# A change to a kernel

A Trainium2 kernel in Tile for eight cores. Each change is traced through the code before it is run; then its result is given, and at the end why.

## The inputs

From the reference program:

~~~python
kernel_name = 'mk_xattn_ffn_d1_seqx_r8_830582'
~~~

The reference program's inputs, by name, type and shape, before any split over the cores:

~~~text
x: bfloat16 [128, 64, 128]
ctx_1024: bfloat16 [128, 64, 128]
L0_xattn_Wq: bfloat16 [128, 128]
L0_xattn_bq: bfloat16 [128]
L0_xattn_Wk: bfloat16 [128, 128]
L0_xattn_bk: bfloat16 [128]
L0_xattn_Wv: bfloat16 [128, 128]
L0_xattn_bv: bfloat16 [128]
L0_xattn_Wo: bfloat16 [128, 128]
L0_xattn_bo: bfloat16 [128]
L0_ffn_weight: bfloat16 [128, 128]
L0_ffn_bias: bfloat16 [128]
L0_ffn_so_conv_w: bfloat16 [32, 4]
L0_ffn_so_conv_b: bfloat16 [32]
L0_ffn_so_gamma: bfloat16 [32]
L0_ffn_so_beta: bfloat16 [32]
L0_ffn_so_lin_w: bfloat16 [128, 32]
L0_ffn_so_lin_b: bfloat16 [128]
L0_ffn_si_conv_w: bfloat16 [32, 4]
L0_ffn_si_conv_b: bfloat16 [32]
L0_ffn_si_gamma: bfloat16 [32]
L0_ffn_si_beta: bfloat16 [32]
L0_ffn_si_lin_w: bfloat16 [128, 32]
L0_ffn_si_lin_b: bfloat16 [128]
~~~

## The kernel

This version passes the check below.

~~~python
import ml_dtypes
import numpy as np
from concourse import mybir
F32 = mybir.dt.float32
BF16 = mybir.dt.bfloat16
ACTF = mybir.ActivationFunctionType
ALU = mybir.AluOpType
AX = mybir.AxisListType
EPS = 1e-5
NEG = -3.0e38
def input_shard_spec():
    return {
        "x": (("core_a", "core_b", "hbm"), None, None),
        "ctx_1024": (("core_a", "core_b", "hbm"), None, None),
    }
def _const_bf16():
    ident = np.eye(128, dtype=np.float32)
    ones_row = np.zeros((128, 128), np.float32)
    ones_row[0] = 1.0
    return np.concatenate([ident, ones_row], axis=1).astype(ml_dtypes.bfloat16)
def _const_f32():
    d = np.arange(128)
    mq = ((d[:, None] // 8) % 4 == np.arange(4)[None, :]).astype(np.float32)
    mb = (d[:, None] // 64 == np.arange(2)[None, :]).astype(np.float32)
    mbr = ((d[:, None] // 32) % 2 == np.arange(2)[None, :]).astype(np.float32)
    m4 = (d[:, None] // 4 == np.arange(32)[None, :]).astype(np.float32)
    return np.concatenate([mq, mb, mbr, m4], axis=1)
def _const_late():
    d = np.arange(128)
    fold = (d[:, None] % 64 == d[None, :] % 64).astype(np.float32) / 16.0
    ident = np.eye(128, dtype=np.float32)
    one = np.ones((128, 128), np.float32)
    epsr = np.tile(np.array([[0.0, EPS / 8.0]], np.float32), (128, 8))
    return np.concatenate([fold, ident, one, epsr], axis=1)
def kernel(tc, ins, outs):
    nc = tc.nc
    x, ctx, out = ins["x"], ins["ctx_1024"], outs[0]
    groups = [list(range(8))]
    d_cb = nc.inline_tensor(_const_bf16(), name="d_cb")
    d_cf = nc.inline_tensor(_const_f32(), name="d_cf")
    d_cl = nc.inline_tensor(_const_late(), name="d_cl")
    PE = nc.tensor
    isq = 1.0 / float(np.sqrt(np.float32(8.0)))
    def row(n):
        return ins[n].rearrange("(o d) -> o d", o=1)
    with (
        tc.sbuf_pool(name="w", bufs=1) as wp,
        tc.sbuf_pool(name="big", bufs=1) as bp,
        tc.sbuf_pool(name="work", bufs=3) as kp,
        tc.psum_pool(name="ps", bufs=2) as pp,
    ):
        x_sb = bp.tile([128, 4, 2, 128], BF16, name="x_sb")
        c_sb = bp.tile([128, 8, 128], BF16, name="c_sb")
        cb = wp.tile([128, 256], BF16, name="cb")
        cf = wp.tile([128, 40], F32, name="cf")
        cl = wp.tile([128, 400], F32, name="cl")
        wq = [wp.tile([128, 128], BF16, name="w_" + n) for n in "qkvo"]
        wff = wp.tile([128, 128], BF16, name="wff")
        lin = wp.tile([128, 2, 2, 32], BF16, name="lin")
        rowsA = wp.tile([3, 128], BF16, name="rowsA")
        rowsB = wp.tile([4, 128], BF16, name="rowsB")
        lrow = wp.tile([1, 512], BF16, name="lrow")
        every = wp.tile([128, 8, 2], F32, name="every")
        gath = bp.tile([128, 4, 8, 256], BF16, name="gath")
        xv = x.rearrange("(G b) (p tt) d -> G (b p) tt d", G=4, tt=2).rearrange("G p tt d -> p G tt d")
        cv = ctx.rearrange("(T b) k d -> T (b k) d", b=2).rearrange("T p d -> p T d")
        nc.scalar.dma_start(out=cb[:], in_=d_cb[:, :])
        nc.sync.dma_start(out=x_sb[:, 0:2, :, :], in_=xv[:, 0:2, :, :])
        nc.sync.dma_start(out=x_sb[:, 2:4, :, :], in_=xv[:, 2:4, :, :])
        nc.scalar.dma_start(out=c_sb[:, 0:4, :], in_=cv[:, 0:4, :])
        nc.sync.dma_start(out=wq[1][:], in_=ins["L0_xattn_Wk"][:, :])
        nc.sync.dma_start(out=wq[0][:], in_=ins["L0_xattn_Wq"][:, :])
        nc.sync.dma_start(out=cf[:], in_=d_cf[:, :])
        nc.sync.dma_start(out=wq[2][:], in_=ins["L0_xattn_Wv"][:, :])
        g = nc.gpsimd
        for i, n in enumerate(["bq", "bk", "bv"]):
            g.dma_start(out=rowsA[i : i + 1, :], in_=row("L0_xattn_" + n))
        nc.sync.dma_start(out=c_sb[:, 4:8, :], in_=cv[:, 4:8, :])
        nc.sync.dma_start(out=wq[3][:], in_=ins["L0_xattn_Wo"][:, :])
        for i, n in enumerate(["so", "si"]):
            g.dma_start(out=rowsB[0:1, i * 32 : i * 32 + 32], in_=row(f"L0_ffn_{n}_gamma"))
            g.dma_start(out=rowsB[1:2, i * 32 : i * 32 + 32], in_=row(f"L0_ffn_{n}_beta"))
            g.dma_start(out=rowsB[2 + i : 3 + i, :], in_=ins[f"L0_ffn_{n}_conv_w"].rearrange("(o g) f -> o (g f)", o=1))
        nc.sync.dma_start(out=lrow[:, 384:512], in_=row("L0_xattn_bo"))
        nc.sync.dma_start(out=cl[:], in_=d_cl[:, :])
        nc.sync.dma_start(out=wff[:], in_=ins["L0_ffn_weight"][:, :])
        for i, n in enumerate(["so", "si"]):
            nc.sync.dma_start(out=lin[:, 0, i, :], in_=ins[f"L0_ffn_{n}_lin_w"][:, :])
            nc.sync.dma_start(out=lrow[:, i * 128 : i * 128 + 128], in_=row(f"L0_ffn_{n}_lin_b"))
        nc.sync.dma_start(out=lrow[:, 256:384], in_=row("L0_ffn_bias"))
        ident, ones1 = cb[:, 0:128], cb[0:1, 128:256]
        c_mq, c_mb, c_mbr, c_m4 = cf[:, 0:4], cf[:, 4:6], cf[:, 6:8], cf[:, 8:40]
        c_fold, c_idf, c_one1, c_eps = cl[:, 0:128], cl[:, 128:256], cl[0:1, 256:384], cl[0:1, 384:400]
        ET = mybir.EngineType
        with (
            tc.collective(replica_groups=groups, shared_outs=[every[:], gath[:]], sems=5) as cc,
            tc.manual_schedule(engines={ET.PE, ET.DVE, ET.Activation, ET.Pool}),
        ):
            V, A, P = nc.vector, nc.scalar, nc.gpsimd
            A.preload_act_table(ACTF.Sqrt)
            warm = wp.tile([128, 128], BF16, name="warm")
            V.memset(warm[:], 0.0)
            wm_ps = pp.tile([128, 128], F32, name="wm_ps", tag="av")
            def spin(n):
                for _ in range(n):
                    PE.matmul(wm_ps[:], warm[:], warm[:], start=True, stop=True)
            spin(26)
            epsc = wp.tile([128, 1], F32, name="epsc")
            V.memset(epsc[:], EPS)
            half = wp.tile([128, 4], F32, name="half")
            V.memset(half[:], -0.5)
            st1 = bp.tile([128, 8, 6], F32, name="st1")
            mv1 = bp.tile([128, 8, 2], F32, name="mv1")
            rs1 = bp.tile([128, 8], F32, name="rs1")
            ve1 = bp.tile([128, 4], F32, name="ve1")
            xn1 = bp.tile([128, 8, 128], BF16, name="xn1")
            x8 = x_sb[:].rearrange("p a b d -> p (a b) d")
            wT = wp.tile([128, 4, 128], BF16, name="wT")
            ctxT = bp.tile([128, 8, 128], BF16, name="ctxT")
            kT = bp.tile([128, 1024], BF16, name="kT")
            vall = bp.tile([128, 8, 16, 2, 9], BF16, name="vall")
            xnT = bp.tile([128, 8, 128], BF16, name="xnT")
            qT = bp.tile([128, 1024], BF16, name="qT")
            qbd = bp.tile([128, 4, 1024], BF16, name="qbd")
            colsA = wp.tile([128, 3], F32, name="colsA")
            def stats1(r):
                for i in r:
                    V.bn_stats(st1[:, i, :], x8[:, i, :])
            def aggr1(r):
                for i in r:
                    V.bn_aggr(mv1[:, i, :], st1[:, i, :])
            def apply1(r):
                for i in r:
                    V.tensor_scalar(xn1[:, i, :], x8[:, i, :], mv1[:, i, 0:1], rs1[:, i : i + 1], ALU.subtract, ALU.mult)
            def wtr(i):
                t = pp.tile([128, 128], BF16, name="wT_ps", tag="mm")
                PE.transpose(t[:], wq[i][:], ident)
                return lambda: A.copy(wT[:, i, :], t[:])
            def ctx_tr(hf):
                t = pp.tile([128, 4, 128], BF16, name="t_ps", tag="sc", bufs=3)
                for i in range(4):
                    PE.transpose(t[:, i, :], c_sb[:, hf * 4 + i, :], ident)
                d = ctxT[:, hf * 4 : hf * 4 + 4, :]
                return (lambda: A.copy(d, t[:])) if hf == 0 else (lambda: V.tensor_copy(d, t[:]))
            def x_tr(hf):
                t = pp.tile([128, 4, 128], BF16, name="xt_ps", tag="mm")
                for i in range(4):
                    PE.transpose(t[:, i, :], xn1[:, hf * 4 + i, :], ident)
                return lambda: V.tensor_copy(xnT[:, hf * 4 : hf * 4 + 4, :], t[:])
            def k_proj(hf):
                t = pp.tile([128, 512], F32, name="k_ps", tag="sc", bufs=3)
                PE.matmul(t[:], wT[:, 1, :], ctxT[:, hf * 4 : hf * 4 + 4, :], start=True, stop=True)
                return lambda: A.activation(kT[:, hf * 512 : hf * 512 + 512], t[:], ACTF.Identity, bias=colsA[:, 1:2])
            def v_proj(hf):
                t = pp.tile([128, 4, 128], F32, name="v_ps", tag="mm")
                for i in range(4):
                    PE.matmul(t[:, i, :], ctxT[:, hf * 4 + i, :], wT[:, 2, :], start=True, stop=True)
                src = t[:].rearrange("p t (h e) -> p t h e", e=8)
                d = vall[:, hf * 4 : hf * 4 + 4, :, :, :]
                return (
                    lambda: A.activation(d[:, :, :, 0, 0:8], src, ACTF.Copy, scale=c_mb[:, 0:1]),
                    lambda: V.tensor_scalar(d[:, :, :, 1, 0:8], src, c_mb[:, 1:2], None, ALU.mult),
                )
            def q_proj(G, n):
                t = pp.tile([128, 256 * n], F32, name="q_ps", tag="sc", bufs=3)
                for i in range(n):
                    PE.matmul(
                        t[:, i * 256 : i * 256 + 256], wT[:, 0, :],
                        xnT[:, (G + i) * 2 : (G + i) * 2 + 2, :].rearrange("d t p -> d p t"), start=True, stop=True)
                cs = slice(G * 256, (G + n) * 256)
                def ev():
                    if G == 0:
                        V.tensor_scalar(qT[:, cs], t[:], colsA[:, 0:1], None, ALU.add)
                    else:
                        A.activation(qT[:, cs], t[:], ACTF.Identity, bias=colsA[:, 0:1])
                def mask():
                    for j in range(4):
                        V.tensor_scalar(qbd[:, j, cs], qT[:, cs], c_mq[:, j : j + 1], None, ALU.mult)
                return ev, mask
            oT = bp.tile([128, 4, 256], BF16, name="oT")
            xb = bp.tile([128, 4, 2, 128], F32, name="xb")
            x1 = bp.tile([128, 4, 2, 128], F32, name="x1")
            fx = bp.tile([128, 4, 2, 2, 128], BF16, name="fx")
            xn2T = bp.tile([128, 4, 2, 128], BF16, name="xn2T")
            xc_ps = pp.tile([128, 512], F32, name="xc_ps", tag="xc", bufs=1)
            bst = bp.tile([128, 2, 6], F32, name="bst")
            cmat = wp.tile([128, 2, 32], BF16, name="cmat")
            S = {}
            def scores(G, pair):
                for gq in pair:
                    S["sc", G, gq] = pp.tile([128, 512], F32, name="sc", tag="sc", bufs=3)
                for T2 in range(2):
                    for gq in pair:
                        for b2 in range(2):
                            c0 = G * 256 + T2 * 128 + b2 * 64
                            pr = slice(gq * 32, gq * 32 + 32)
                            PE.matmul(
                                S["sc", G, gq][b2 * 64 : b2 * 64 + 64, T2 * 256 : T2 * 256 + 256],
                                kT[pr, c0 : c0 + 64], qbd[pr, :, c0 : c0 + 64],
                                start=True, stop=True, tile_position=(gq * 32, b2 * 64))
            def ex(G, gq):
                pt = kp.tile([128, 2, 4, 64], BF16, name="pt", tag="pt", bufs=6)
                A.activation(pt[:].rearrange("p b c d -> p (b c d)"), S["sc", G, gq][:], ACTF.Exp, scale=isq)
                S["pt", G, gq] = pt
            def avmm(G, pair):
                if pair == QA:
                    S["av", G] = pp.tile([128, 2, 2, 8, 9], F32, name="av", tag="av")
                for T2 in range(2):
                    for j in range(4):
                        for gq in pair:
                            h2, hp = gq // 2, (gq % 2) * 4 + j
                            PE.matmul(
                                S["av", G][h2 * 64 : h2 * 64 + 64, T2, :, hp, :], S["pt", G, gq][:, T2, j, :],
                                vall[:, G * 2 + T2, gq * 4 + j, :, :], start=True, stop=True,
                                tile_position=(0, h2 * 64))
            QA, QB = (0, 2), (1, 3)
            def norm_o(G):
                rl = kp.tile([128, 32], F32, name="rl", tag="rl")
                o = kp.tile([128, 2, 2, 8, 8], BF16, name="o", tag="o")
                avv = S["av", G][:].rearrange("p a b c e -> p (a b c) e")
                V.reciprocal(rl[:], avv[:, :, 8])
                V.tensor_tensor(
                    o[:].rearrange("p a b c e -> p (a b c) e"), avv[:, :, 0:8],
                    rl[:].unsqueeze(2).broadcast_to([128, 32, 8]), ALU.mult)
                S["o", G] = o
            def otr(G):
                oT_ps = pp.tile([128, 256], F32, name="oT_ps", tag="mm")
                for T2 in range(2):
                    for b2 in range(2):
                        for h2 in range(2):
                            c0 = T2 * 128 + b2 * 64
                            PE.matmul(
                                oT_ps[h2 * 64 : h2 * 64 + 64, c0 : c0 + 64],
                                S["o", G][:, T2, b2, :, :].rearrange("p a b -> p (a b)"),
                                ident[:, h2 * 64 : h2 * 64 + 64], start=True, stop=True, tile_position=(0, h2 * 64))
                return lambda: A.copy(oT[:, G, :], oT_ps[:])
            def wo(G):
                t = pp.tile([128, 2, 128], F32, name="wo_ps", tag="mm")
                for tt in range(2):
                    PE.matmul(
                        t[:, tt, :], oT[:, G, :].rearrange("p (a b) -> p a b", b=2)[:, :, tt], wT[:, 3, :],
                        start=True, stop=True)
                return lambda: V.tensor_tensor(x1[:, G, :, :], t[:], xb[:, G, :, :], ALU.add)
            def ln2a(G):
                st = kp.tile([128, 2, 6], F32, name="st2", tag="st2")
                mv = kp.tile([128, 2, 2], F32, name="mv2", tag="mv2")
                ve = kp.tile([128, 2], F32, name="ve2", tag="ve2")
                rs = kp.tile([128, 2], F32, name="rs2", tag="rs2")
                for i in range(2):
                    V.bn_stats(st[:, i, :], x1[:, G, i, :])
                for i in range(2):
                    V.bn_aggr(mv[:, i, :], st[:, i, :])
                V.tensor_scalar(ve[:], mv[:, :, 1], EPS, None, ALU.add)
                P.tensor_tensor(rs[:], ve[:], half[:, 0:2], ALU.pow)
                S["ln2", G] = mv, rs
            def ln2b(G):
                mv, rs = S["ln2", G]
                for i in range(2):
                    V.tensor_scalar(
                        fx[:, G, i, 1, :], x1[:, G, i, :], mv[:, i, 0:1], rs[:, i : i + 1], ALU.subtract, ALU.mult)
            def x2tr(G):
                t = pp.tile([128, 2, 128], BF16, name="x2t_ps", tag="mm")
                for tt in range(2):
                    PE.transpose(t[:, tt, :], fx[:, G, tt, 1, :], ident)
                return lambda: A.copy(xn2T[:, G, :, :], t[:])
            def conv(G):
                hf = G // 2
                hs = slice(hf * 64, hf * 64 + 64)
                cs = slice((G % 2) * 256, (G % 2) * 256 + 256)
                PE.matmul(
                    xc_ps[hs, cs], cmat[:].rearrange("p a b -> p (a b)"),
                    xn2T[:, G, :, :].rearrange("p a b -> p (a b)"), start=True, stop=True, tile_position=(0, hf * 64))
                return lambda: V.bn_stats(bst[hs, G % 2, :], xc_ps[hs, cs])
            stats1(range(0, 4))
            aggr1(range(0, 4))
            A.activation(rs1[:, 0:4], mv1[:, 0:4, 1], ACTF.Sqrt, bias=epsc[:])
            ev_c0 = ctx_tr(0)
            ev_c0()
            stats1(range(4, 6))
            V.reciprocal(rs1[:, 0:4], rs1[:, 0:4])
            e1 = wtr(1)
            e1()
            e0 = wtr(0)
            e0()
            spin(6)
            apply1(range(0, 4))
            ca_ps = pp.tile([128, 3], BF16, name="ca_ps", tag="mm")
            PE.transpose(ca_ps[:], rowsA[:], ident[0:3, 0:3])
            V.tensor_copy(colsA[:], ca_ps[:])
            ev_k0 = k_proj(0)
            ev_k0()
            A.preload_act_table(ACTF.Exp)
            ev_x0 = x_tr(0)
            ev_x0()
            spin(4)
            ev_q0, mask0 = q_proj(0, 1)
            ev_q1, mask1 = q_proj(1, 1)
            stats1(range(6, 8))
            aggr1(range(4, 8))
            V.tensor_scalar(ve1[:], mv1[:, 4:8, 1], EPS, None, ALU.add)
            P.tensor_tensor(rs1[:, 4:8], ve1[:], half[:], ALU.pow)
            for b2 in range(2):
                P.tensor_copy(
                    vall[:, :, :, b2, 8].rearrange("p a b -> p (a b)"), c_mb[:, b2 : b2 + 1].broadcast_to([128, 128]))
            ev_q0()
            e2 = wtr(2)
            e2()
            mask0()
            spin(6)
            va, vb = v_proj(0)
            va()
            scores(0, QA)
            ex(0, 0)
            vb()
            ev_q1()
            scores(0, (1,))
            ex(0, 2)
            mask1()
            ex(0, 1)
            scores(0, (3,))
            apply1(range(4, 8))
            e3 = wtr(3)
            ex(0, 3)
            e3()
            avmm(0, QA)
            ev_x1 = x_tr(1)
            ev_x1()
            scores(1, QA)
            ex(1, 0)
            ev_c1 = ctx_tr(1)
            ev_c1()
            avmm(0, QB)
            norm_o(0)
            ev_q2, mask2 = q_proj(2, 2)
            ex(1, 2)
            ev_q2()
            ot0 = otr(0)
            ot0()
            bvb = wp.tile([128, 128], BF16, name="bvb")
            V.tensor_copy(bvb[:], colsA[:, 2:3].broadcast_to([128, 128]))
            mask2()
            bo_ps = pp.tile([128, 128], F32, name="bo_ps", tag="mm")
            PE.matmul(bo_ps[:], ones1, lrow[:, 384:512], start=True, stop=False)
            PE.matmul(bo_ps[:], bvb[:], wT[:, 3, :], start=False, stop=True)
            bo2 = wp.tile([128, 128], F32, name="bo2")
            V.tensor_copy(bo2[:], bo_ps[:])
            for G in range(4):
                P.tensor_tensor(
                    xb[:, G, :, :], x_sb[:, G, :, :], bo2[:].unsqueeze(1).broadcast_to([128, 2, 128]), ALU.add)
            scores(1, QB)
            ev_k1 = k_proj(1)
            ex(1, 1)
            ev_k1()
            ex(1, 3)
            avmm(1, QA)
            va, vb = v_proj(1)
            va()
            vb()
            scores(2, QA)
            x1f = wo(0)
            x1f()
            ln2a(0)
            ex(2, 0)
            avmm(1, QB)
            norm_o(1)
            ex(2, 2)
            V.tensor_copy(rowsB[0:2, 64:128], rowsB[0:2, 0:64])
            cb_ps = pp.tile([128, 4], BF16, name="cb_ps", tag="mm")
            PE.transpose(cb_ps[:], rowsB[:], ident[0:4, 0:4])
            colsB = wp.tile([128, 4], F32, name="colsB")
            V.tensor_copy(colsB[:], cb_ps[:])
            for br in range(2):
                V.tensor_scalar(cmat[:, br, :], c_m4, colsB[:, 2 + br : 3 + br], None, ALU.mult)
            scores(2, QB)
            ot1 = otr(1)
            ex(2, 1)
            ot1()
            ln2b(0)
            ex(2, 3)
            x1f = wo(1)
            avmm(2, QA)
            x2e = x2tr(0)
            x2e()
            x1f()
            ln2a(1)
            scores(3, QA)
            ex(3, 0)
            cv0 = conv(0)
            avmm(2, QB)
            cv0()
            norm_o(2)
            ex(3, 2)
            scores(3, QB)
            ot2 = otr(2)
            ln2b(1)
            ex(3, 1)
            ot2()
            ex(3, 3)
            x1f = wo(2)
            avmm(3, QA)
            x2e = x2tr(1)
            x2e()
            x1f()
            ln2a(2)
            cv1 = conv(1)
            avmm(3, QB)
            cv1()
            norm_o(3)
            ot3 = otr(3)
            ot3()
            ln2b(2)
            x1f = wo(3)
            x2e = x2tr(2)
            x2e()
            x1f()
            ln2a(3)
            cv2 = conv(2)
            cv2()
            ln2b(3)
            x2e = x2tr(3)
            x2e()
            cv3 = conv(3)
            cv3()
            bmv = kp.tile([128, 2], F32, name="bmv", tag="bmv")
            V.bn_aggr(bmv[:], bst[:].rearrange("p a b -> p (a b)"))
            pay = wp.tile([128, 2], F32, name="pay")
            A.mul(pay[:, 0:1], bmv[:, 0:1], -1.0)
            V.scalar_tensor_tensor(pay[:, 1:2], bmv[:, 0:1], bmv[:, 0:1], bmv[:, 1:2], ALU.mult, ALU.add)
            inc = cc.remote_dma_broadcast_einops(every[:], pay[:], remote_sem=cc.sems[4], repeat="R p f -> S p R f")
            cc.wait_inc(cc.sems[4], inc, acquire=[every[:]])
            A.preload_act_table(ACTF.Gelu)
            P.tensor_copy(lin[:, 1, :, :], lin[:, 0, :, :])
            lt_ps = pp.tile([128, 128], BF16, name="lt_ps", tag="mm")
            PE.transpose(lt_ps[:], lin[:].rearrange("c a b g -> c (a b g)"), ident)
            LIN = wp.tile([128, 2, 128], BF16, name="LIN")
            for br in range(2):
                V.tensor_scalar(LIN[:, br, :], lt_ps[:], c_mbr[:, br : br + 1], None, ALU.mult)
            for G in range(4):
                fu_ps = pp.tile([128, 2, 128], F32, name="fu_ps", tag="sc", bufs=3)
                for tt in range(2):
                    PE.matmul(fu_ps[:, tt, :], xn2T[:, G, tt, :], wff[:], start=True, stop=True)
                V.tensor_copy(fx[:, G, :, 0, :], fu_ps[:])
            s_ps = pp.tile([128, 8, 2], F32, name="s_ps", tag="av")
            s2 = s_ps[:].rearrange("p a b -> p (a b)")
            PE.matmul(s2, c_one1, c_eps, start=True, stop=False)
            PE.matmul(s2, c_fold, every[:].rearrange("p a b -> p (a b)"), start=False, stop=True)
            sm = kp.tile([128, 2], F32, name="sm", tag="sm")
            V.tensor_reduce(sm[:], s_ps[:].rearrange("p r s -> p s r"), axis=AX.X, op=ALU.add)
            vv = kp.tile([128, 1], F32, name="vv", tag="vv")
            V.scalar_tensor_tensor(vv[:], sm[:, 0:1], sm[:, 0:1], sm[:, 1:2], ALU.mult, ALU.subtract)
            V.tensor_scalar(vv[:], vv[:], -1.0, EPS, ALU.mult, ALU.max)
            rstd = kp.tile([128, 1], F32, name="rstd", tag="rstd")
            P.tensor_tensor(rstd[:], vv[:], half[:, 0:1], ALU.pow)
            scl = kp.tile([128, 1], F32, name="scl", tag="scl")
            V.tensor_tensor(scl[:], rstd[:], colsB[:, 0:1], ALU.mult)
            shf = kp.tile([128, 1], F32, name="shf", tag="shf")
            V.scalar_tensor_tensor(shf[:], scl[:], sm[:, 0:1], colsB[:, 1:2], ALU.mult, ALU.add)
            xa = bp.tile([128, 512], BF16, name="xa")
            for cs in (slice(0, 128), slice(128, 512)):
                A.activation(xa[:, cs], xc_ps[:, cs], ACTF.Gelu, bias=shf[:], scale=scl[:])
            y = bp.tile([128, 4, 2, 128], BF16, name="y")
            ov = out.rearrange("(R G b) (p t) d -> G (b p) R (t d)", R=8, G=4, t=2)
            lgs = bp.tile([128, 8, 2, 128], F32, name="lgs")
            mx = bp.tile([128, 8, 2, 32], F32, name="mx")
            nm = bp.tile([128, 8, 2], F32, name="nm")
            ll = bp.tile([128, 8, 2], F32, name="ll")
            rl = bp.tile([128, 8, 2], F32, name="rl8")
            T = {}
            def logits(t):
                hf = t // 4
                c0 = (t % 4) * 128
                lg = pp.tile([128, 256], F32, name="lg", tag="sc", bufs=3)
                PE.matmul(lg[:], ones1, lrow[:, 0:256], start=True, stop=False)
                PE.matmul(
                    lg[:], xa[hf * 64 : hf * 64 + 64, c0 : c0 + 128],
                    LIN[hf * 64 : hf * 64 + 64, :, :].rearrange("p a b -> p (a b)"),
                    start=False, stop=True, tile_position=(hf * 64, 0))
                d = lgs[:, t, :, :].rearrange("p a b -> p (a b)")
                return (lambda: V.tensor_copy(d, lg[:])) if t == 0 else (lambda: A.copy(d, lg[:]))
            def vmax(t, r):
                for br in (1, 0):
                    V.max(mx[:, t, br, r * 8 : r * 8 + 8], lgs[:, t, br, :] if r == 0 else T["wk", t, br][:])
            def vrep(t, r):
                for br in (1, 0):
                    if r == 0:
                        T["wk", t, br] = kp.tile([128, 128], F32, name="wk", tag="wk", bufs=4)
                    wk = T["wk", t, br]
                    V.match_replace(
                        wk[:], mx[:, t, br, r * 8 : r * 8 + 8], lgs[:, t, br, :] if r == 0 else wk[:], NEG)
            def exps(t):
                A.mul(nm[:, t, :], mx[:, t, :, 0], -1.0)
                e = kp.tile([128, 2, 128], F32, name="e", tag="e")
                for br in (1, 0):
                    A.activation(
                        e[:, br, :], lgs[:, t, br, :], ACTF.Exp, bias=nm[:, t, br : br + 1],
                        accum_out=ll[:, t, br : br + 1])
                T["e", t] = e
            def efm(t):
                ef = kp.tile([128, 2, 128], F32, name="ef", tag="ef")
                P.tensor_tensor(ef[:], T["e", t][:], fx[:, t // 2, t % 2, :, :], ALU.mult)
                T["ef", t] = ef
            def diag(t):
                dg = kp.tile([128, 2, 128], BF16, name="dg", tag="dg")
                for br in (1, 0):
                    A.mul(dg[:, br, :], ident, rl[:, t, br : br + 1])
                T["dg", t] = dg
            def gate_pool(t):
                gm = kp.tile([128, 2, 128], BF16, name="gm", tag="gm")
                mk = kp.tile([128, 2, 128], F32, name="mk", tag="mk")
                for br in (1, 0):
                    P.tensor_scalar(mk[:, br, :], lgs[:, t, br, :], mx[:, t, br, 31:32], None, ALU.is_ge)
                P.tensor_tensor(gm[:], mk[:], T["ef", t][:], ALU.mult)
                T["gm", t] = gm
            def gate_dve(t):
                gm = kp.tile([128, 2, 128], BF16, name="gm", tag="gm")
                for br in (1, 0):
                    V.scalar_tensor_tensor(
                        gm[:, br, :], lgs[:, t, br, :], mx[:, t, br, 31:32], T["ef", t][:, br, :], ALU.is_ge, ALU.mult)
                T["gm", t] = gm
            def fin(t):
                G, tt = t // 2, t % 2
                gm, dg = T["gm", t], T["dg", t]
                y_ps = pp.tile([128, 128], F32, name="y_ps", tag="mm")
                xt_ps = pp.tile([128, 128], F32, name="xst_ps", tag="av")
                PE.matmul(y_ps[:], c_idf, x1[:, G, tt, :], start=True, stop=False)
                PE.matmul(y_ps[:], ones1, lrow[:, 256:384], start=False, stop=False)
                PE.matmul(xt_ps[:], gm[:, 1, :], dg[:, 1, :], start=True, stop=True)
                PE.matmul(y_ps[:], dg[:, 0, :], gm[:, 0, :], start=False, stop=False)
                xsT = kp.tile([128, 128], BF16, name="xsT", tag="xsT")
                A.copy(xsT[:], xt_ps[:])
                PE.matmul(y_ps[:], xsT[:], wff[:], start=False, stop=True)
                return lambda: A.copy(y[:, G, tt, :], y_ps[:])
            def send(G):
                inc = cc.remote_dma_broadcast_einops(
                    gath[:, G, :, :], y[:, G, :, :].rearrange("p a b -> p (a b)"), remote_sem=cc.sems[G],
                    repeat="R p f -> S p R f")
                cc.wait_inc(cc.sems[G], inc, acquire=[gath[:, G, :, :]])
                nc.sync.dma_start(out=ov[G], in_=gath[:, G, :, :])
            cp0 = logits(0)
            cp0()
            cp1 = logits(1)
            cp1()
            A.preload_act_table(ACTF.Exp)
            for t in range(8):
                vmax(t, 0)
                exps(t)
                vrep(t, 0)
                vmax(t, 1)
                if t + 2 < 8:
                    logits(t + 2)()
                if t > 0:
                    gate_pool(t - 1)
                    yev = fin(t - 1)
                efm(t)
                vrep(t, 1)
                vmax(t, 2)
                vrep(t, 2)
                V.reciprocal(rl[:, t, :], ll[:, t, :])
                diag(t)
                if t > 0:
                    yev()
                    if t % 2 == 0:
                        send(t // 2 - 1)
                vmax(t, 3)
            gate_dve(7)
            fin(7)()
            send(3)
~~~

## The check

Each version is built for the chip and then run in the instruction-level simulator with its race detector on. The run must end, and the outputs must be finite and agree with the reference within bounds. A version can fail by a data race, a semaphore race, a deadlock, NaN or inf, wrong values, a read of memory that it has not written, or a refusal by the build. The simulator fills memory that was never written with NaN and refuses most reads of bytes that still belong to an earlier tile. Tile gives a tile its slot at its first write; tiles of one tag take their slots in the order in which the code first writes them, while other ready work may be reordered; a deadlock over slots is found when the kernel is built.

## Change 1, to the kernel above

~~~diff
--- before.py
+++ after.py
@@ -61,12 +61,16 @@
         rowsB = wp.tile([4, 128], BF16, name="rowsB")
         lrow = wp.tile([1, 512], BF16, name="lrow")
         every = wp.tile([128, 8, 2], F32, name="every")
-        gath = bp.tile([128, 4, 8, 256], BF16, name="gath")
+        gath = bp.tile([128, 3, 8, 256], BF16, name="gath")
+        gath3 = bp.tile([64, 2, 8, 256], BF16, name="gath3")
         xv = x.rearrange("(G b) (p tt) d -> G (b p) tt d", G=4, tt=2).rearrange("G p tt d -> p G tt d")
         cv = ctx.rearrange("(T b) k d -> T (b k) d", b=2).rearrange("T p d -> p T d")
         nc.scalar.dma_start(out=cb[:], in_=d_cb[:, :])
         nc.sync.dma_start(out=x_sb[:, 0:2, :, :], in_=xv[:, 0:2, :, :])
-        nc.sync.dma_start(out=x_sb[:, 2:4, :, :], in_=xv[:, 2:4, :, :])
+        nc.sync.dma_start(out=x_sb[:, 2, :, :], in_=xv[:, 2, :, :])
+        nc.sync.dma_start(
+            out=x_sb[:, 3, :, :],
+            in_=x.rearrange("(G b) s d -> G (b s) d", G=4)[3].rearrange("(tt p) d -> p tt d", tt=2))
         nc.scalar.dma_start(out=c_sb[:, 0:4, :], in_=cv[:, 0:4, :])
         nc.sync.dma_start(out=wq[1][:], in_=ins["L0_xattn_Wk"][:, :])
         nc.sync.dma_start(out=wq[0][:], in_=ins["L0_xattn_Wq"][:, :])
@@ -93,7 +97,7 @@
         c_fold, c_idf, c_one1, c_eps = cl[:, 0:128], cl[:, 128:256], cl[0:1, 256:384], cl[0:1, 384:400]
         ET = mybir.EngineType
         with (
-            tc.collective(replica_groups=groups, shared_outs=[every[:], gath[:]], sems=5) as cc,
+            tc.collective(replica_groups=groups, shared_outs=[every[:], gath[:], gath3[:]], sems=6) as cc,
             tc.manual_schedule(engines={ET.PE, ET.DVE, ET.Activation, ET.Pool}),
         ):
             V, A, P = nc.vector, nc.scalar, nc.gpsimd
@@ -123,6 +127,9 @@
             qT = bp.tile([128, 1024], BF16, name="qT")
             qbd = bp.tile([128, 4, 1024], BF16, name="qbd")
             colsA = wp.tile([128, 3], F32, name="colsA")
+            for b2 in range(2):
+                P.tensor_copy(
+                    vall[:, :, :, b2, 8].rearrange("p a b -> p (a b)"), c_mb[:, b2 : b2 + 1].broadcast_to([128, 128]))
             def stats1(r):
                 for i in r:
                     V.bn_stats(st1[:, i, :], x8[:, i, :])
@@ -135,9 +142,9 @@
             def wtr(i):
                 t = pp.tile([128, 128], BF16, name="wT_ps", tag="mm")
                 PE.transpose(t[:], wq[i][:], ident)
-                return lambda: A.copy(wT[:, i, :], t[:])
+                return lambda f=A.copy: f(wT[:, i, :], t[:])
             def ctx_tr(hf):
-                t = pp.tile([128, 4, 128], BF16, name="t_ps", tag="sc", bufs=3)
+                t = pp.tile([128, 4, 128], BF16, name="t_ps", tag="mm")
                 for i in range(4):
                     PE.transpose(t[:, i, :], c_sb[:, hf * 4 + i, :], ident)
                 d = ctxT[:, hf * 4 : hf * 4 + 4, :]
@@ -148,7 +155,7 @@
                     PE.transpose(t[:, i, :], xn1[:, hf * 4 + i, :], ident)
                 return lambda: V.tensor_copy(xnT[:, hf * 4 : hf * 4 + 4, :], t[:])
             def k_proj(hf):
-                t = pp.tile([128, 512], F32, name="k_ps", tag="sc", bufs=3)
+                t = pp.tile([128, 512], F32, name="k_ps", **({"tag": "sc", "bufs": 3} if hf == 0 else {"tag": "mm"}))
                 PE.matmul(t[:], wT[:, 1, :], ctxT[:, hf * 4 : hf * 4 + 4, :], start=True, stop=True)
                 return lambda: A.activation(kT[:, hf * 512 : hf * 512 + 512], t[:], ACTF.Identity, bias=colsA[:, 1:2])
             def v_proj(hf):
@@ -159,14 +166,16 @@
                 d = vall[:, hf * 4 : hf * 4 + 4, :, :, :]
                 return (
                     lambda: A.activation(d[:, :, :, 0, 0:8], src, ACTF.Copy, scale=c_mb[:, 0:1]),
-                    lambda: V.tensor_scalar(d[:, :, :, 1, 0:8], src, c_mb[:, 1:2], None, ALU.mult),
+                    (lambda: V.tensor_scalar(d[:, :, :, 1, 0:8], src, c_mb[:, 1:2], None, ALU.mult)) if hf == 0 else
+                    (lambda: A.activation(d[:, :, :, 1, 0:8], src, ACTF.Copy, scale=c_mb[:, 1:2])),
                 )
             def q_proj(G, n):
-                t = pp.tile([128, 256 * n], F32, name="q_ps", tag="sc", bufs=3)
+                t = pp.tile([128, 256 * n], F32, name="q_ps", **({"tag": "sc", "bufs": 3} if G < 2 else {"tag": "mm"}))
                 for i in range(n):
+                    src = xnT[:, (G + i) * 2 : (G + i) * 2 + 2, :]
                     PE.matmul(
                         t[:, i * 256 : i * 256 + 256], wT[:, 0, :],
-                        xnT[:, (G + i) * 2 : (G + i) * 2 + 2, :].rearrange("d t p -> d p t"), start=True, stop=True)
+                        src if G + i == 3 else src.rearrange("d t p -> d p t"), start=True, stop=True)
                 cs = slice(G * 256, (G + n) * 256)
                 def ev():
                     if G == 0:
@@ -237,9 +246,9 @@
             def wo(G):
                 t = pp.tile([128, 2, 128], F32, name="wo_ps", tag="mm")
                 for tt in range(2):
-                    PE.matmul(
-                        t[:, tt, :], oT[:, G, :].rearrange("p (a b) -> p a b", b=2)[:, :, tt], wT[:, 3, :],
-                        start=True, stop=True)
+                    src = oT[:, G, tt * 128 : tt * 128 + 128] if G == 3 else (
+                        oT[:, G, :].rearrange("p (a b) -> p a b", b=2)[:, :, tt])
+                    PE.matmul(t[:, tt, :], src, wT[:, 3, :], start=True, stop=True)
                 return lambda: V.tensor_tensor(x1[:, G, :, :], t[:], xb[:, G, :, :], ALU.add)
             def ln2a(G):
                 st = kp.tile([128, 2, 6], F32, name="st2", tag="st2")
@@ -282,31 +291,27 @@
             e1()
             e0 = wtr(0)
             e0()
-            spin(6)
+            spin(4)
             apply1(range(0, 4))
-            ca_ps = pp.tile([128, 3], BF16, name="ca_ps", tag="mm")
+            stats1(range(6, 8))
+            ev_k0 = k_proj(0)
+            ev_x0 = x_tr(0)
+            ca_ps = pp.tile([128, 3], BF16, name="ca_ps", tag="av")
             PE.transpose(ca_ps[:], rowsA[:], ident[0:3, 0:3])
             V.tensor_copy(colsA[:], ca_ps[:])
-            ev_k0 = k_proj(0)
             ev_k0()
+            ev_x0()
+            e2 = wtr(2)
+            aggr1(range(4, 8))
+            A.activation(rs1[:, 4:8], mv1[:, 4:8, 1], ACTF.Sqrt, bias=epsc[:])
             A.preload_act_table(ACTF.Exp)
-            ev_x0 = x_tr(0)
-            ev_x0()
+            e2(V.tensor_copy)
             spin(4)
             ev_q0, mask0 = q_proj(0, 1)
             ev_q1, mask1 = q_proj(1, 1)
-            stats1(range(6, 8))
-            aggr1(range(4, 8))
-            V.tensor_scalar(ve1[:], mv1[:, 4:8, 1], EPS, None, ALU.add)
-            P.tensor_tensor(rs1[:, 4:8], ve1[:], half[:], ALU.pow)
-            for b2 in range(2):
-                P.tensor_copy(
-                    vall[:, :, :, b2, 8].rearrange("p a b -> p (a b)"), c_mb[:, b2 : b2 + 1].broadcast_to([128, 128]))
             ev_q0()
-            e2 = wtr(2)
-            e2()
             mask0()
-            spin(6)
+            spin(4)
             va, vb = v_proj(0)
             va()
             scores(0, QA)
@@ -315,119 +320,100 @@
             ev_q1()
             scores(0, (1,))
             ex(0, 2)
+            V.reciprocal(rs1[:, 4:8], rs1[:, 4:8])
+            apply1(range(4, 8))
             mask1()
+            ev_c1 = ctx_tr(1)
             ex(0, 1)
             scores(0, (3,))
-            apply1(range(4, 8))
-            e3 = wtr(3)
-            ex(0, 3)
-            e3()
-            avmm(0, QA)
             ev_x1 = x_tr(1)
             ev_x1()
+            ev_c1()
+            ex(0, 3)
+            avmm(0, QA)
             scores(1, QA)
+            ev_q2, mask2 = q_proj(2, 2)
+            ev_q2()
             ex(1, 0)
-            ev_c1 = ctx_tr(1)
-            ev_c1()
             avmm(0, QB)
             norm_o(0)
-            ev_q2, mask2 = q_proj(2, 2)
+            mask2()
             ex(1, 2)
-            ev_q2()
-            ot0 = otr(0)
-            ot0()
+            ev_k1 = k_proj(1)
+            ev_k1()
+            scores(1, QB)
+            ex(1, 1)
+            e3 = wtr(3)
+            e3(A.copy)
+            ot = otr(0)
+            ot()
+            va, vb = v_proj(1)
+            ex(1, 3)
+            va()
+            vb()
             bvb = wp.tile([128, 128], BF16, name="bvb")
-            V.tensor_copy(bvb[:], colsA[:, 2:3].broadcast_to([128, 128]))
-            mask2()
+            P.tensor_copy(bvb[:], colsA[:, 2:3].broadcast_to([128, 128]))
             bo_ps = pp.tile([128, 128], F32, name="bo_ps", tag="mm")
             PE.matmul(bo_ps[:], ones1, lrow[:, 384:512], start=True, stop=False)
             PE.matmul(bo_ps[:], bvb[:], wT[:, 3, :], start=False, stop=True)
             bo2 = wp.tile([128, 128], F32, name="bo2")
             V.tensor_copy(bo2[:], bo_ps[:])
-            for G in range(4):
+            P.tensor_tensor(
+                xb[:, 0, :, :], x_sb[:, 0, :, :], bo2[:].unsqueeze(1).broadcast_to([128, 2, 128]), ALU.add)
+            P.tensor_copy(rowsB[0:2, 64:128], rowsB[0:2, 0:64])
+            x1e = wo(0)
+            colsB = wp.tile([128, 4], F32, name="colsB")
+            x2e = None
+            for G in range(1, 4):
+                avmm(G, QA)
+                if G < 3:
+                    scores(G + 1, QA)
+                    ex(G + 1, 0)
+                if x2e:
+                    x2e()
+                x1e()
+                ln2a(G - 1)
                 P.tensor_tensor(
                     xb[:, G, :, :], x_sb[:, G, :, :], bo2[:].unsqueeze(1).broadcast_to([128, 2, 128]), ALU.add)
-            scores(1, QB)
-            ev_k1 = k_proj(1)
-            ex(1, 1)
-            ev_k1()
-            ex(1, 3)
-            avmm(1, QA)
-            va, vb = v_proj(1)
-            va()
-            vb()
-            scores(2, QA)
-            x1f = wo(0)
-            x1f()
-            ln2a(0)
-            ex(2, 0)
-            avmm(1, QB)
-            norm_o(1)
-            ex(2, 2)
-            V.tensor_copy(rowsB[0:2, 64:128], rowsB[0:2, 0:64])
-            cb_ps = pp.tile([128, 4], BF16, name="cb_ps", tag="mm")
-            PE.transpose(cb_ps[:], rowsB[:], ident[0:4, 0:4])
-            colsB = wp.tile([128, 4], F32, name="colsB")
-            V.tensor_copy(colsB[:], cb_ps[:])
-            for br in range(2):
-                V.tensor_scalar(cmat[:, br, :], c_m4, colsB[:, 2 + br : 3 + br], None, ALU.mult)
-            scores(2, QB)
-            ot1 = otr(1)
-            ex(2, 1)
-            ot1()
-            ln2b(0)
-            ex(2, 3)
-            x1f = wo(1)
-            avmm(2, QA)
-            x2e = x2tr(0)
+                avmm(G, QB)
+                norm_o(G)
+                if G < 3:
+                    ex(G + 1, 2)
+                    scores(G + 1, QB)
+                    ex(G + 1, 1)
+                if x2e:
+                    cv = conv(G - 2)
+                    cv()
+                else:
+                    cb_ps = pp.tile([128, 4], BF16, name="cb_ps", tag="mm")
+                    PE.transpose(cb_ps[:], rowsB[:], ident[0:4, 0:4])
+                    V.tensor_copy(colsB[:], cb_ps[:])
+                    for br in range(2):
+                        V.tensor_scalar(cmat[:, br, :], c_m4, colsB[:, 2 + br : 3 + br], None, ALU.mult)
+                ot = otr(G)
+                ot()
+                ln2b(G - 1)
+                if G < 3:
+                    ex(G + 1, 3)
+                x1e = wo(G)
+                x2e = x2tr(G - 1)
+            x1e()
             x2e()
-            x1f()
-            ln2a(1)
-            scores(3, QA)
-            ex(3, 0)
-            cv0 = conv(0)
-            avmm(2, QB)
-            cv0()
-            norm_o(2)
-            ex(3, 2)
-            scores(3, QB)
-            ot2 = otr(2)
-            ln2b(1)
-            ex(3, 1)
-            ot2()
-            ex(3, 3)
-            x1f = wo(2)
-            avmm(3, QA)
-            x2e = x2tr(1)
-            x2e()
-            x1f()
-            ln2a(2)
-            cv1 = conv(1)
-            avmm(3, QB)
-            cv1()
-            norm_o(3)
-            ot3 = otr(3)
-            ot3()
-            ln2b(2)
-            x1f = wo(3)
-            x2e = x2tr(2)
-            x2e()
-            x1f()
             ln2a(3)
-            cv2 = conv(2)
-            cv2()
+            cv = conv(2)
+            cv()
             ln2b(3)
             x2e = x2tr(3)
             x2e()
-            cv3 = conv(3)
-            cv3()
+            cv = conv(3)
+            cv()
             bmv = kp.tile([128, 2], F32, name="bmv", tag="bmv")
             V.bn_aggr(bmv[:], bst[:].rearrange("p a b -> p (a b)"))
             pay = wp.tile([128, 2], F32, name="pay")
             A.mul(pay[:, 0:1], bmv[:, 0:1], -1.0)
             V.scalar_tensor_tensor(pay[:, 1:2], bmv[:, 0:1], bmv[:, 0:1], bmv[:, 1:2], ALU.mult, ALU.add)
-            inc = cc.remote_dma_broadcast_einops(every[:], pay[:], remote_sem=cc.sems[4], repeat="R p f -> S p R f")
-            cc.wait_inc(cc.sems[4], inc, acquire=[every[:]])
+            inc = cc.remote_dma_broadcast_einops(every[:], pay[:], remote_sem=cc.sems[5], repeat="R p f -> S p R f")
+            cc.wait_inc(cc.sems[5], inc, acquire=[every[:]])
             A.preload_act_table(ACTF.Gelu)
             P.tensor_copy(lin[:, 1, :, :], lin[:, 0, :, :])
             lt_ps = pp.tile([128, 128], BF16, name="lt_ps", tag="mm")
@@ -435,15 +421,18 @@
             LIN = wp.tile([128, 2, 128], BF16, name="LIN")
             for br in range(2):
                 V.tensor_scalar(LIN[:, br, :], lt_ps[:], c_mbr[:, br : br + 1], None, ALU.mult)
-            for G in range(4):
+            def full(G):
                 fu_ps = pp.tile([128, 2, 128], F32, name="fu_ps", tag="sc", bufs=3)
                 for tt in range(2):
                     PE.matmul(fu_ps[:, tt, :], xn2T[:, G, tt, :], wff[:], start=True, stop=True)
-                V.tensor_copy(fx[:, G, :, 0, :], fu_ps[:])
+                (V.tensor_copy if G == 0 else A.copy)(fx[:, G, :, 0, :], fu_ps[:])
+            for G in range(3):
+                full(G)
             s_ps = pp.tile([128, 8, 2], F32, name="s_ps", tag="av")
             s2 = s_ps[:].rearrange("p a b -> p (a b)")
             PE.matmul(s2, c_one1, c_eps, start=True, stop=False)
             PE.matmul(s2, c_fold, every[:].rearrange("p a b -> p (a b)"), start=False, stop=True)
+            full(3)
             sm = kp.tile([128, 2], F32, name="sm", tag="sm")
             V.tensor_reduce(sm[:], s_ps[:].rearrange("p r s -> p s r"), axis=AX.X, op=ALU.add)
             vv = kp.tile([128, 1], F32, name="vv", tag="vv")
@@ -458,8 +447,11 @@
             xa = bp.tile([128, 512], BF16, name="xa")
             for cs in (slice(0, 128), slice(128, 512)):
                 A.activation(xa[:, cs], xc_ps[:, cs], ACTF.Gelu, bias=shf[:], scale=scl[:])
-            y = bp.tile([128, 4, 2, 128], BF16, name="y")
+            y = bp.tile([128, 3, 2, 128], BF16, name="y")
+            y3 = bp.tile([64, 2, 256], BF16, name="y3")
             ov = out.rearrange("(R G b) (p t) d -> G (b p) R (t d)", R=8, G=4, t=2)
+            ov3 = out.rearrange("(R G b) s d -> G R (b s) d", R=8, G=4)[3].rearrange(
+                "R (tt p par) d -> tt p R (par d)", tt=2, par=2)
             lgs = bp.tile([128, 8, 2, 128], F32, name="lgs")
             mx = bp.tile([128, 8, 2, 32], F32, name="mx")
             nm = bp.tile([128, 8, 2], F32, name="nm")
@@ -509,33 +501,57 @@
                 mk = kp.tile([128, 2, 128], F32, name="mk", tag="mk")
                 for br in (1, 0):
                     P.tensor_scalar(mk[:, br, :], lgs[:, t, br, :], mx[:, t, br, 31:32], None, ALU.is_ge)
+                if t == 6:
+                    efm(7)
                 P.tensor_tensor(gm[:], mk[:], T["ef", t][:], ALU.mult)
                 T["gm", t] = gm
-            def gate_dve(t):
-                gm = kp.tile([128, 2, 128], BF16, name="gm", tag="gm")
-                for br in (1, 0):
-                    V.scalar_tensor_tensor(
-                        gm[:, br, :], lgs[:, t, br, :], mx[:, t, br, 31:32], T["ef", t][:, br, :], ALU.is_ge, ALU.mult)
-                T["gm", t] = gm
+            def gate_dve(t, br):
+                if br == 1:
+                    T["gm", t] = kp.tile([128, 2, 128], BF16, name="gm", tag="gm")
+                V.scalar_tensor_tensor(
+                    T["gm", t][:, br, :], lgs[:, t, br, :], mx[:, t, br, 31:32], T["ef", t][:, br, :],
+                    ALU.is_ge, ALU.mult)
             def fin(t):
                 G, tt = t // 2, t % 2
                 gm, dg = T["gm", t], T["dg", t]
-                y_ps = pp.tile([128, 128], F32, name="y_ps", tag="mm")
+                last = G == 3
+                y_ps = pp.tile([64, 2, 128] if last else [128, 1, 128], F32, name="y_ps", tag="mm")
                 xt_ps = pp.tile([128, 128], F32, name="xst_ps", tag="av")
-                PE.matmul(y_ps[:], c_idf, x1[:, G, tt, :], start=True, stop=False)
-                PE.matmul(y_ps[:], ones1, lrow[:, 256:384], start=False, stop=False)
+                def acc(lhsT, rhs, start=False, stop=False):
+                    for par in range(2 if last else 1):
+                        w = lhsT.rearrange("p (a b) -> p a b", b=2)[:, :, par] if last else lhsT
+                        PE.matmul(y_ps[:, par, :], w, rhs, start=start, stop=stop and (par == 1 or not last))
+                if last:
+                    for par in range(2):
+                        sl = lambda m: m.rearrange("p (a b) -> p a b", b=2)[:, :, par]
+                        PE.matmul(y_ps[:, par, :], sl(c_idf), x1[:, G, tt, :], start=par == 0, stop=False)
+                        PE.matmul(y_ps[:, par, :], sl(ones1), lrow[:, 256:384], start=False, stop=False)
+                else:
+                    acc(c_idf, x1[:, G, tt, :], start=True)
+                    acc(ones1, lrow[:, 256:384])
                 PE.matmul(xt_ps[:], gm[:, 1, :], dg[:, 1, :], start=True, stop=True)
-                PE.matmul(y_ps[:], dg[:, 0, :], gm[:, 0, :], start=False, stop=False)
                 xsT = kp.tile([128, 128], BF16, name="xsT", tag="xsT")
                 A.copy(xsT[:], xt_ps[:])
-                PE.matmul(y_ps[:], xsT[:], wff[:], start=False, stop=True)
-                return lambda: A.copy(y[:, G, tt, :], y_ps[:])
+                if last:
+                    acc(xsT[:], wff[:])
+                    if t == 7:
+                        vmax7so()
+                    acc(dg[:, 0, :], gm[:, 0, :], stop=True)
+                    return lambda: A.copy(y3[:, tt, :].rearrange("p (a b) -> p a b", a=2), y_ps[:])
+                acc(dg[:, 0, :], gm[:, 0, :])
+                acc(xsT[:], wff[:], stop=True)
+                return lambda: A.copy(y[:, G, tt, :], y_ps[:, 0, :])
             def send(G):
                 inc = cc.remote_dma_broadcast_einops(
                     gath[:, G, :, :], y[:, G, :, :].rearrange("p a b -> p (a b)"), remote_sem=cc.sems[G],
                     repeat="R p f -> S p R f")
                 cc.wait_inc(cc.sems[G], inc, acquire=[gath[:, G, :, :]])
                 nc.sync.dma_start(out=ov[G], in_=gath[:, G, :, :])
+            def send3(tt):
+                inc = cc.remote_dma_broadcast_einops(
+                    gath3[:, tt, :, :], y3[:, tt, :], remote_sem=cc.sems[3 + tt], repeat="R p f -> S p R f")
+                cc.wait_inc(cc.sems[3 + tt], inc, acquire=[gath3[:, tt, :, :]])
+                nc.sync.dma_start(out=ov3[tt], in_=gath3[:, tt, :, :])
             cp0 = logits(0)
             cp0()
             cp1 = logits(1)
@@ -551,7 +567,8 @@
                 if t > 0:
                     gate_pool(t - 1)
                     yev = fin(t - 1)
-                efm(t)
+                if t < 7:
+                    efm(t)
                 vrep(t, 1)
                 vmax(t, 2)
                 vrep(t, 2)
@@ -559,9 +576,16 @@
                 diag(t)
                 if t > 0:
                     yev()
-                    if t % 2 == 0:
+                    if t == 7:
+                        send3(0)
+                    elif t % 2 == 0:
                         send(t // 2 - 1)
-                vmax(t, 3)
-            gate_dve(7)
+                if t < 7:
+                    vmax(t, 3)
+            V.max(mx[:, 7, 1, 24:32], T["wk", 7, 1][:])
+            gate_dve(7, 1)
+            def vmax7so():
+                V.max(mx[:, 7, 0, 24:32], T["wk", 7, 0][:])
+                gate_dve(7, 0)
             fin(7)()
-            send(3)
+            send3(1)
~~~

### Trace

1. The hunks, in order.
 - `gath` shrinks to three groups. `gath3` [64,2,8,256] is added. `x_sb[:,3]` gets its own DMA with a new token layout.
 - `shared_outs` gains `gath3[:]`, and `sems` goes from 5 to 6.
 - The ones column of `vall` is written earlier, on Pool.
 - `wtr` takes the copy function. `ctx_tr`, `k_proj(1)` and `q_proj(2,2)` move from tag "sc" to "mm". `v_proj(1)`'s second half moves to ScalarE.
 - `q_proj` and `wo` index group 3 differently.
 - The prologue is reordered: `ca_ps` goes to tag "av", and the second `rs1` half goes through Sqrt and reciprocal.
 - The attention pipeline becomes a loop over G = 1..3, with `xb` written per group.
 - `every` uses sem 5. `full(3)` comes after the statistics matmul. `y3` and `ov3` are added.
 - `efm(7)` moves into `gate_pool(6)`. `gate_dve` is split by branch. `fin` has a `last` path, and `send3` is added.

2. Group 3 layout. Each group holds 4 batches of 64 tokens, n = 0..255. Groups 0..2 keep partition n//2 and tt = n%2. The new load `"(tt p) d -> p tt d"` gives tt = n//128 and p = n%128. Does every consumer agree? `src if G + i == 3` reads xnT as (t p), which is n order. `oT[:, G, tt * 128 : tt * 128 + 128]` selects tokens tt*128..+127. `xb`, `x1`, `fx` and `xn2T` are indexed by (p, tt) throughout. conv's statistics do not depend on column order. Consistent.

3. Output of group 3. `w = ...[:, :, par]` picks tokens 2a+par, so `y_ps[a, par]` is token tt*128+2a+par. `ov3` splits `(tt p par)` with tt=2, par=2, p=64, and merges `(par d)` to 256. `y3[:, tt, :]` is [64,256], `gath3[:, tt]` is [64,8,256] and `ov3[tt]` is [64,8,256]. Token 255: tt=1, a=63, par=1. The shapes and positions match.

4. PSUM bits in `fin(6)`. The tile [64,2,128] F32 is 1024 bytes in one bank, on quadrants 0 and 1. Does par 1 accumulate on stale data? Only par 0's first matmul has `start=par == 0`. Its zero region is the whole bank on both quadrants, as the Trainium skill's PSUM page states. Par 1's `c_idf` matmul has start False, finds clear bits at columns 128..255 and overwrites them; the bias then adds. No second start follows, so par 0's sum survives. `stop` falls on par 1 only, and that page gives it no effect. The stride-2 stationary slice is a legal free-dim step.

5. Who writes the bytes `fin(7)` reads? At t=7 `exps(7)` precedes `gate_pool(6)`, which calls `efm(7)`, so `T["e",7]` exists and `T["ef",7]` is set. `if t < 7` skips the second call. After the loop `V.max(mx[:, 7, 1, 24:32]...)` precedes `gate_dve(7, 1)`, which creates `T["gm",7]`. `vmax7so` is bound before `fin(7)()` and is called before the matmul on `gm[:, 0, :]`. In `fin(6)` the test `t == 7` is false. PE's wait for gm[:,0] cannot block VectorE: `vmax7so` needs only `wk`, `lgs` and `ef`. It closes there.

6. Semaphores. `send(0..2)` runs at t=2,4,6 on sems 0..2. `send3(0)` runs at t=7 on sem 3, after `yev` of fin(6). `send3(1)` uses sem 4, `every` sem 5. With `sems=6` the indices are 0..5, and each gets one broadcast. The two halves of `gath3` and `y3` are disjoint bytes, so the out DMA of half 0 and the arrivals for half 1 do not meet.

7. Tag "mm", two slots, prologue: ctx0, w1, w0, x_tr0, w2, v0, ctx1, x_tr1, q2, k1, w3, otr0, v1, bo, wo0. Tile n needs n-2 or n-1 evacuated. w0 needs `ev_c0`; x_tr0 needs `e1`; w2 needs `e0`; v0 needs `ev_x0`; ctx1 needs `e2`; x_tr1 needs va and vb of v0; q2 needs `ev_x1`, and k1 needs `ev_c1`, both on VectorE before `mask2`; w3 needs `ev_q2`; otr0 needs `ev_k1`; v1 needs `e3`; bo needs `ot`; wo0 needs v1's two ScalarE copies or bo2's copy. Does an evacuator sit behind something that waits on the later tile? `ev_x1` precedes `ev_c1` on VectorE, and PE fills both before `avmm(0, QA)`. `ev_q2` precedes `ex(1,0)` on ScalarE, while PE runs `scores(1, QA)` first, which needs slots freed by ex(0,2) and ex(0,1), both earlier. No cycle.

8. The loop. G=1: cb needs bo2's copy; otr1 needs `x1e` of wo0; wo1 needs colsB's copy; x2tr0 needs `ot`, and its input `ln2b(0)` is issued before. G=2: `x2e` and `x1e` come ahead of otr2 and wo2; x2tr1 needs otr2's copy. G=3: the same with x2tr2. Afterwards `x1e()` and `x2e()` precede x2tr3. Every release is issued before the matching fill.

9. Tag "sc", three slots: k0, q0, q1, then score tiles. sc(0,1) needs `ex(0,0)`, issued on ScalarE before `ev_q1`. In the loop, `scores(G+1,QB)` needs ex(G,3) and ex(G+1,0), both earlier. Tag "pt", six: ex(2,0) is the ninth and needs `avmm(0, QB)`, earlier; ex(3,0), the thirteenth, needs `avmm(1, QB)`, earlier. Tag "av": `wm_ps` and `ca_ps` hold the two slots. av0 follows the last spin and the colsA copy. Banks: 2+2+3+1 = 8.

10. Reads before writes. `xb[:,1]` is written in iteration 1 and read by `x1e` in iteration 2; `xb[:,3]` is read after the loop. `colsA` precedes `ev_k0`, `bvb` and `ev_q0`. `wT[:,3]` is copied by `e3(A.copy)` before bo. `rowsB[0:2,64:128]` is filled by Pool before cb. `kT`'s second half is ready by `ev_k1` before `scores(2)`; `qbd` by `mask2`. `vall`'s second half precedes `avmm(2)`; its ones column waits for the DMA into `cf`. `cmat` is set at G=1 and conv(0) comes at G=2. `ve1` is no longer used.

11. Engines and tables. The Sqrt for `rs1[:,4:8]` precedes `preload_act_table(ACTF.Exp)` on ScalarE, and the reciprocal precedes `apply1(range(4, 8))`. Pool's new copies touch only SBUF (`colsA`, `rowsB`, `bvb`). `full(1..3)` uses `A.copy` from PSUM to bf16 SBUF, which is allowed. `full(3)` is ahead of `logits`, and its fx is read by `efm(6)`. `gath3` adds 4 KiB net and `y3` 0.5 KiB; the growth is small.

12. What remains is the 64-partition broadcast of `y3`. The Trainium skill does not say how that helper treats 64 partitions; the printed operands match in shape. The riskiest access is par 1's unstarted accumulation in `y_ps`, closed by `start=par == 0` on the first matmul of that bank. The forecast is a pass.

Verdict before the run: it passes the check (chance of passing: 83 in 100).

### Result

The version passed the check.

## Why change 1 passed

A near version deadlocked:

~~~text
concourse.bass_interp.DeadlockException: Deadlock detected!
Tile ca_ps_254 (needed by I-255, InstMatmult from kernel.py::300) is waiting for a slot of tag 'av' of pool 'ps' (bufs=1); all of that tag's slots are held by wm_ps_159.
If the tiles on a line above must be live at the same time, raise bufs= for their tag or give some of them another tag.
Core 0, ins I-256, InstTensorCopy from kernel.py::301 deadlocked waiting for instruction I-255, InstMatmult from kernel.py::300 to complete in instruction I-256
Core 0, ins I-257, InstActivation from kernel.py::160 deadlocked waiting for instruction I-256, InstTensorCopy from kernel.py::301 to complete in instruction I-257
[cut]
~~~

From that version to this one (the hunks that bear on the fault; 9 others are left out):

~~~diff
--- before.py
+++ after.py
@@ -105,5 +105,5 @@
             warm = wp.tile([128, 128], BF16, name="warm")
             V.memset(warm[:], 0.0)
-            wm_ps = pp.tile([128, 128], F32, name="wm_ps", tag="av", bufs=1)
+            wm_ps = pp.tile([128, 128], F32, name="wm_ps", tag="av")
             def spin(n):
                 for _ in range(n):
@@ -214,5 +214,5 @@
             def avmm(G, pair):
                 if pair == QA:
-                    S["av", G] = pp.tile([128, 2, 2, 8, 9], F32, name="av", tag="av", bufs=1)
+                    S["av", G] = pp.tile([128, 2, 2, 8, 9], F32, name="av", tag="av")
                 for T2 in range(2):
                     for j in range(4):
@@ -297,5 +297,5 @@
             ev_k0 = k_proj(0)
             ev_x0 = x_tr(0)
-            ca_ps = pp.tile([128, 3], BF16, name="ca_ps", tag="av", bufs=1)
+            ca_ps = pp.tile([128, 3], BF16, name="ca_ps", tag="av")
             PE.transpose(ca_ps[:], rowsA[:], ident[0:3, 0:3])
             V.tensor_copy(colsA[:], ca_ps[:])
~~~

The place most easily broken is `ca_ps`, which change 1 moves from tag "mm" to tag "av". That tag already holds `wm_ps`, and `wm_ps` is still in use: two later `spin(4)` calls, one after `e2(V.tensor_copy)` and one after `mask0()`, write it again. Its slot therefore cannot be released before them, and under `tc.manual_schedule` they stand behind the `ca_ps` transpose on the PE queue.

What keeps it right is the pool's `bufs=2`, inherited by `tag="av"` with no override: `ca_ps` takes the second slot while `wm_ps` keeps the first. `S["av", 0]`, the third tile, is first written in `avmm(0, QA)`, after the last spin and after the `colsA` copy.

The near version set `bufs=1` on `wm_ps`, `av` and `ca_ps`. Its message bears this out: `ca_ps_254` waits for a slot of 'av' "(bufs=1)", all held by `wm_ps_159`. I-256, the copy out of `ca_ps`, and I-257, the `kT` activation that needs `colsA` as bias, then wait in turn. The deciding rule, that a tile waits until a slot of its tag is released, comes from the message.

The near version's other hunks are not printed, and the message names none of their tiles. Change 1 fills eight PSUM banks: 2+2+3+1.

The trace in hindsight. The forecast was right. Step 9 decided it: "`wm_ps` and `ca_ps` hold the two slots. av0 follows the last spin and the colsA copy." That is the point the near version breaks, though the step does not spell out that the spins after `ca_ps` keep `wm_ps` live. The 1024-byte `y_ps` of step 4, and step 11's 4 KiB and 0.5 KiB all recount. The pass settles, for the simulator, the doubt left in step 12 about the broadcast from 64 partitions; a run on a chip was not made. No step rested on left-out lines.

To carry over. When a PSUM tile is moved to another tag, check whether the tile already holding that tag is written again later on the same in-order queue, and count the tag's slots against all tiles live at that point.
